# Adds gated wavelet detail, then pointwise convolution, channel layer norm, ReLU

A Trainium2 kernel in raw Bass, and a series of changes to it. Each change is traced through the code, then its result is given.

The first phase filters 128 images with banded wavelet matmuls along H and then along W, gates the detail on ACT and DVE, and stores the result in `m_dram`. The second phase walks 65 steps of eight tiles, 16 tiles to a full `trip`: PE adds the channel-mixed `x_rows` and the upsampled detail in PSUM, DVE copies the sum into `y`, ACT squares it, and PE averages the squares over channels. ACT and DVE turn each step's variance into a reciprocal root by Ln, Exp and a Newton step, PE spreads it over the partitions, DVE multiplies it into `z`, and ACT applies scale, bias and ReLU before SP stores the rows. Normalisation trails the convolution by `LAG` = 15 tiles, while `y` and `z` hold 16 tiles each. Every engine has its own queue, and explicit semaphores alone order them, including vector operations that depend on each other.

## The inputs

The reference program's inputs, by name, type and shape:

~~~text
x: float32 [2, 64, 512, 512]
L0_conv_conv_w: float32 [64, 64]
L0_conv_conv_b: float32 [64]
L0_conv_ln_w: float32 [64]
L0_conv_ln_b: float32 [64]
~~~

## The kernel

This version passes the check below.

~~~python
from contextlib import ExitStack
import concourse.bass as bass
from concourse import mybir
import numpy as np
F32 = mybir.dt.float32
F32R = mybir.dt.float32r
ALU = mybir.AluOpType
ACT = mybir.ActivationFunctionType
AX = mybir.AxisListType
B, C, H, W = 2, 64, 512, 512
P = 128
NIMG = B * C
TAPS = 8
L = (H + TAPS - 1) // 2
NB = H // P
BW = P // 2 + 3
HALF = P + 3
LAP = 2 * HALF - L
K_GATE = 0.1
LN_EPS = 1e-5
GATE_ONE = 1.0 + 1e-8 / K_GATE ** 2
MB = 88
MSTART = [0, MB, 2 * HALF - MB]
MPAD = L + 2
SEG = [(0, 172), (172, 170), (342, 170)]
SEGLOW = [0, 86, L - MB]
PAIRS = L + 1
RG = 4
TPS = B * RG
STEPS = PAIRS // RG
TRIPS = STEPS // 2
WCOLS = 2 * RG
VB = 4
LOW = P // VB // 2
M_LAG = 3
Z_LAG = 5
LAG = 2 * TPS - 1
def filter_bands():
    lo = np.array([0.23037781330885523, 0.7148465705525415, 0.6308807679295904, -0.02798376941698385,
                   -0.18703481171888114, 0.030841381835986965, 0.032883011666982945,
                   -0.010597401784997278], dtype=np.float32)
    hi = (lo * np.array([-1.0, 1.0] * 4, dtype=np.float32))[::-1]
    full = np.zeros((2, L, H), np.float32)
    for f, taps in enumerate((lo, hi)):
        for n in range(L):
            for k in range(TAPS):
                i = 2 * n - (TAPS - 2) + k
                i = -1 - i if i < 0 else 2 * H - 1 - i if i >= H else i
                full[f, n, i] += taps[k]
    bands = np.zeros((P, NB, 2, BW), np.float32)
    for q in range(NB):
        bands[:, q] = full[:, q * BW - 3 * q:q * BW - 3 * q + BW, q * P:(q + 1) * P].transpose(2, 0, 1)
    return bands
def lerp(n):
    s = (n + 0.5) * L / H - 0.5
    i = int(np.floor(s))
    f = s - i
    return i, (0.0 if i < 0 else 1.0 if i + 1 >= L else 1.0 - f), (1.0 if i < 0 else 0.0 if i + 1 >= L else f)
def column_upsampler():
    up = np.zeros((MB, W), np.float32)
    for (w0, n), low in zip(SEG, SEGLOW):
        for w in range(w0, w0 + n):
            i, a, b = lerp(w)
            for k, v in ((i, a), (i + 1, b)):
                if v:
                    up[k - low, w] = v
    return up
def first_row(pair):
    return (8097 * pair - 2000) // 4096
def row_weights():
    f = np.zeros((2, C, PAIRS, 2), np.float32)
    seen = np.zeros(H, int)
    for pair in range(PAIRS):
        for g in range(2):
            h = tile_row(pair) + g
            i, a, b = lerp(h)
            if i + 1 == pair:
                seen[h] += 1
                f[0, :, pair, g], f[1, :, pair, g] = -a, -b
    assert (seen == 1).all()
    return f.reshape(P, 2 * PAIRS)
def tile_row(pair):
    return 0 if pair == 0 else H - 2 if pair == PAIRS - 1 else first_row(pair)
def selectors():
    p = np.arange(P)
    mean = np.zeros((P, TPS // VB, P // VB), np.float32)
    spread = np.zeros((P, TPS, P), np.float32)
    for v in range(TPS // VB):
        for at in (0, LOW):
            mean[p, v, at + 2 * v + p // C] = 1.0 / C
    for t in range(TPS):
        for at in (0, LOW):
            spread[at + P // VB * (t % VB) + 2 * (t // VB) + p // C, t, p] = 1.0
    minus_low = -(p % (P // VB) >= LOW).astype(np.float32)[:, None]
    return mean, spread, minus_low
def build(nc, x, conv_wt, conv_b, ln_w, ln_b, c_bands, c_up, c_rows, c_mean, c_spread, c_low, out):
    m_dram = nc.dram_tensor("m_scratch", (NIMG, MPAD, L), F32, kind="Internal").ap()
    x_img = x.rearrange("b c (q p) w -> (b c) p q w", p=P)
    x_rows_of = x.rearrange("b c h w -> b h c w")
    out_rows_of = out.rearrange("b c h w -> b h c w")
    with ExitStack() as ctx:
        def sb(name, shape, dt=F32):
            return ctx.enter_context(nc.sbuf_tensor(name, shape, dt))
        def sem(name):
            return ctx.enter_context(nc.semaphore(name))
        bands = sb("bands", [P, NB, 2, BW])
        up_in = sb("up_in", [MB, W])
        up_w = sb("up_w", [MB, W], F32R)
        rows_f = sb("rows_f", [P, 2 * PAIRS])
        mean_sel = sb("mean_sel", [P, TPS // VB, P // VB])
        spread_sel = sb("spread_sel", [P, TPS, P], F32R)
        minus_low = sb("minus_low", [P, 1])
        gate_one = sb("gate_one", [P, 1])
        ln_eps = sb("ln_eps", [P, 1])
        zero_row = sb("zero_row", [P, L])
        w_t = sb("w_t", [P, C])
        w_sum = sb("w_sum", [P, 1])
        w_cent = sb("w_cent", [P, C])
        w_blk = sb("w_blk", [P, 2, C])
        b_rows = sb("b_rows", [P, C])
        b_sum = sb("b_sum", [P, 1])
        b_col = sb("b_col", [P, 1])
        b_cent = sb("b_cent", [P, 1])
        lnw_col = sb("lnw_col", [P, 1])
        lnb_col = sb("lnb_col", [P, 1])
        rec = sb("rec", [MB, 2, 3, L])
        resid = sb("resid", [MB, 3, L])
        scaled = sb("scaled", [MB, 3, L])
        x_rows = sb("x_rows", [P, 2, B, RG, W])
        m_out = sb("m_out", [MB, 2, 3, L])
        m_rows = sb("m_rows", [P, 2, B, RG, L])
        w_rows = sb("w_rows", [P, 2, WCOLS, C])
        q_hi = sb("q_hi", [MB, 2, 3, P], F32R)
        q_lo = sb("q_lo", [MB, 2, 3, P], F32R)
        y_sq = sb("y_sq", [P, 2 * VB, W])
        y = sb("y", [P, 2, TPS, W])
        z = sb("z", [P, 2, TPS, W])
        def part(tensor, rows, at, shape):
            dims = [chr(ord("a") + i) for i in range(len(tensor.shape) - 1)]
            flat = tensor[:].rearrange(f"p {' '.join(dims)} -> p ({' '.join(dims)})")
            n = int(np.prod(shape))
            to = [chr(ord("a") + i) for i in range(len(shape))]
            ap = flat[0:rows, at:at + n].rearrange(f"p ({' '.join(to)}) -> p {' '.join(to)}",
                                                   **dict(zip(to[:-1], shape[:-1])))
            return ap, at + n
        x_in, _ = part(y, P, 0, (2, NB, W))
        hfilt, _ = part(x_rows, P, 2 * TPS * W - 2 * NB * 2 * 2 * HALF, (2, NB, 2, 2 * HALF))
        spread_in, _ = part(x_rows, P, 0, (TPS, P))
        sq, _ = part(y_sq, MB, 0, (3, 2, L))
        uv, at = part(z, MB, 0, (2, 3, 2, L))
        det, at = part(z, MB, at, (2, 3, L))
        energy, at = part(z, MB, at, (3, L))
        logd, _ = part(z, MB, at, (3, L))
        var = sb("var", [P, W])
        lvar = sb("lvar", [P, W])
        r_try = sb("r_try", [P, W])
        vr = sb("vr", [P, W])
        vrr = sb("vrr", [P, W])
        rstd = sb("rstd", [P, W])
        r_hi = sb("r_hi", [P, W], F32R)
        r_parts = sb("r_parts", [P, 2, W], F32R)
        banks = ctx.enter_context(nc.psum_tensor("banks", [P, 8, 512], F32))
        bands_in = sem("bands_in")
        const_in = sem("const_in")
        cleared = sem("cleared")
        pads_out = sem("pads_out")
        dve_chain = sem("dve_chain")
        ready = sem("ready")
        x_landed = [sem(f"x_landed{i}") for i in range(2)]
        m_stored = [sem(f"m_stored{i}") for i in range(2)]
        h_done = sem("h_done")
        h_act = sem("h_act")
        h_dve = sem("h_dve")
        folded = sem("folded")
        w_done = sem("w_done")
        uv_done = sem("uv_done")
        sq_done = sem("sq_done")
        det_done = sem("det_done")
        energy_done = sem("energy_done")
        log_done = sem("log_done")
        rec_done = sem("rec_done")
        resid_done = sem("resid_done")
        scaled_done = sem("scaled_done")
        m_done = sem("m_done")
        xr_landed = [[sem(f"xr_landed{i}{b}") for b in range(B)] for i in range(2)]
        mr_landed = [[sem(f"mr_landed{i}{b}") for b in range(B)] for i in range(2)]
        z_stored = [sem(f"z_stored{b}") for b in range(B)]
        wr_done = sem("wr_done")
        q_done = sem("q_done")
        qhi_done = sem("qhi_done")
        q_copied = sem("q_copied")
        y_done = sem("y_done")
        ysq_done = sem("ysq_done")
        y_copied = sem("y_copied")
        v_done = sem("v_done")
        var_done = sem("var_done")
        lvar_done = sem("lvar_done")
        rtry_done = sem("rtry_done")
        vr_done = sem("vr_done")
        vrr_done = sem("vrr_done")
        rstd_done = sem("rstd_done")
        rhi_done = sem("rhi_done")
        r_done = sem("r_done")
        bc_done = sem("bc_done")
        norm_done = sem("norm_done")
        relu_done = [sem(f"relu_done{b}") for b in range(B)]
        NCONST = 10
        WREADY = 1
        block = ctx.enter_context(nc.Block())
        def h_bank(col_block):
            pair = banks[:, 2 * (col_block % 2):2 * (col_block % 2) + 2, 0:2 * HALF]
            return pair.rearrange("p h (f n) -> p h f n", f=2)
        def w_bank(row_block):
            return banks[0:MB, 4 + 2 * (row_block % 2):6 + 2 * (row_block % 2), 0:L]
        def q_bank(t):
            return banks[0:MB, t % 2, 0:3 * P].rearrange("p (s m) -> p s m", s=3)
        def y_bank(t):
            return banks[:, 2 + t % 2, :]
        def v_bank(step):
            return banks[:, 4 + step % 2, :]
        def z_tile(k):
            return z[:, k // TPS % 2, k % TPS, :]
        def bc_bank(t):
            return banks[:, 6 + t % 2, :]
        @block.sync
        def _(sp):
            def load_image(i, u):
                sp.dma_start(x_in[:, u], x_img[i]).then_inc(x_landed[u], 16)
            sp.dma_start(bands[:], c_bands).then_inc(bands_in, 16)
            load_image(0, 0)
            for dst, src in ((up_in[:], c_up), (rows_f[:], c_rows),
                             (mean_sel[:], c_mean), (spread_in, c_spread), (minus_low[:], c_low)):
                sp.dma_start(dst, src).then_inc(const_in, 16)
            sp.dma_start(w_t[:], bass.AP(conv_wt.tensor, 0, [[0, 2], [C, C], [1, C]])).then_inc(const_in, 16)
            for col, src in ((b_col, conv_b), (lnw_col, ln_w), (lnb_col, ln_b)):
                sp.dma_start(col[:], bass.AP(src.tensor, 0, [[0, 2], [1, C], [1, 1]])).then_inc(const_in, 16)
            sp.dma_start(b_rows[:], bass.AP(conv_b.tensor, 0, [[0, P], [1, C]])).then_inc(const_in, 16)
            sp.wait_ge(cleared, 1)
            sp.dma_start(m_dram[:, 0, :], zero_row[:]).then_inc(pads_out, 16)
            sp.dma_start(m_dram[:, MPAD - 1, :], zero_row[:]).then_inc(pads_out, 16)
            load_image(1, 1)
            def store_m(i2, u):
                sp.wait_ge(m_done, 2 * i2 + u + 1)
                for k, at, rows, n in ((0, 0, MB, 0), (1, 0, P - MB, MB),
                                       (1, HALF - MB, L - MB - P, P), (2, 0, MB, L - MB)):
                    sp.dma_start(m_dram[2 * i2 + u, 1 + n:1 + n + rows, :],
                                 m_out[at:at + rows, u, k, :]).then_inc(m_stored[u], 16)
            def images(p, store=True):
                for u in range(2):
                    sp.wait_ge(h_done, 8 * p + NB * u - NB)
                    load_image(2 * p + u, u)
                    if store:
                        store_m(p - M_LAG, u)
            for p in range(1, M_LAG):
                images(p, store=False)
            with sp.Fori(M_LAG, NIMG // 2) as p:
                images(p)
            def load_x(step, u, t):
                b, r = t // RG, t % RG
                pair = RG * step + r
                low = tile_row(pair) if isinstance(step, int) else first_row(pair)
                if not (isinstance(step, int) and step < 2):
                    sp.wait_ge(y_done, TPS * step - 2 * TPS + t + 1)
                sp.dma_start(x_rows[:, u, b, r, :], x_rows_of[b, bass.ds(low, 2)]).then_inc(xr_landed[u][b], 16)
            def load_m(step, u, b):
                if not (isinstance(step, int) and step < 2):
                    sp.wait_ge(q_done, TPS * step - 2 * TPS + RG * b + RG)
                for s in range(2):
                    src = m_dram[b * C:(b + 1) * C, bass.ds(RG * step + s, RG), :]
                    sp.dma_start(m_rows[s * C:(s + 1) * C, u, b], src).then_inc(mr_landed[u][b], 16)
            def store_z(step, u, j):
                b, r = j % B, j // B
                t = RG * b + r
                sp.wait_ge(relu_done[b], 16 * RG * step + 16 * (r + 1))
                sp.wait_ge(z_stored[b], 16 * RG * step + 16 * (r + 1))
                low, rows = first_row(RG * step + r), slice(0, P)
                if isinstance(step, int):
                    low = tile_row(RG * step + r)
                    if RG * step + r == PAIRS - 1:
                        low, rows = H - 1, slice(C, P)
                n = (rows.stop - rows.start) // C
                sp.dma_start(out_rows_of[b, bass.ds(low, n)], z[rows, u, t, :]).then_inc(z_stored[b], 16)
            for t in range(RG):
                load_x(0, 0, t)
            sp.wait_ge(pads_out, 32)
            for u in range(2):
                sp.wait_ge(m_stored[u], 4 * 16 * (C // 2))
            for u in range(2):
                load_m(u, u, 0)
            for i2 in range(NIMG // 2 - M_LAG, NIMG // 2 - 1):
                for u in range(2):
                    store_m(i2, u)
            sp.wait_ge(w_done, 3 * (NIMG - 1))
            for t in range(RG, TPS):
                load_x(0, 0, t)
            sp.wait_ge(w_done, 3 * NIMG)
            for t in range(TPS):
                load_x(1, 1, t)
            for u in range(2):
                store_m(NIMG // 2 - 1, u)
            for u in range(2):
                sp.wait_ge(m_stored[u], 4 * 16 * (NIMG // 2))
            for u in range(2):
                load_m(u, u, 1)
            def step(n, u, store=True):
                for t in range(TPS):
                    if store:
                        store_z(n - Z_LAG, (u - Z_LAG) % 2, t)
                    if t % RG == 0:
                        load_m(n, u, t // RG)
                    load_x(n, u, t)
            for n in range(2, 6):
                step(n, n % 2, store=(n >= Z_LAG))
            with sp.Fori(3, TRIPS) as p:
                for u in range(2):
                    step(2 * p + u, u)
            step(STEPS - 1, 0)
            for n in range(STEPS - Z_LAG, STEPS):
                for j in range(TPS):
                    store_z(n, n % 2, j)
            for b in range(B):
                sp.wait_ge(z_stored[b], 16 * PAIRS + 16)
        @block.tensor
        def _(pe):
            def h_filters(i2, u, first=False):
                pe.wait_ge(x_landed[u], 16 * i2 + 16)
                for q in range(NB):
                    if not (first and q < 2):
                        done = 8 * i2 + NB * u + q - 1
                        pe.wait_ge(h_act, done)
                        pe.wait_ge(h_dve, done)
                    o = h_bank(q)
                    for k in range(NB):
                        n = 64 * (k % 2)
                        last = nc.tensor.matmul(o[:, k // 2, :, n:n + BW], x_in[:, u, k, q * P:(q + 1) * P],
                                                bands[:, k], start=(k % 2 == 0), stop=(k % 2 == 1),
                                                skip_group_check=True)
                    last.then_inc(h_done, 1)
            def w_filters(i2, u, first=False):
                pe.wait_ge(folded, 2 * i2 + u + 1)
                for k in range(3):
                    if not (first and k < 2):
                        done = 6 * i2 + 3 * u + k - 1
                        pe.wait_ge(uv_done, done)
                    o = w_bank(3 * u + k)
                    for f in range(2):
                        for q in range(NB):
                            last = nc.tensor.matmul(o[:, f, 64 * q:64 * q + BW],
                                                    hfilt[:, u, q, 1 - f, MSTART[k]:MSTART[k] + MB],
                                                    bands[:, q, f, :], start=(q == 0), stop=(q == NB - 1),
                                                    skip_group_check=True)
                    last.then_inc(w_done, 1)
            pe.wait_ge(bands_in, 16)
            h_filters(0, 0, first=True)
            h_filters(0, 1)
            w_filters(0, 0, first=True)
            h_filters(1, 0)
            w_filters(0, 1)
            with pe.Fori(1, NIMG // 2 - 1) as p:
                h_filters(p, 1)
                w_filters(p, 0)
                h_filters(p + 1, 0)
                w_filters(p, 1)
            h_filters(NIMG // 2 - 1, 1)
            w_filters(NIMG // 2 - 1, 0)
            w_filters(NIMG // 2 - 1, 1)
            def conv_m(p, k):
                p, k = p + k // (2 * TPS), k % (2 * TPS)
                u, b, r = k // TPS, k % TPS // RG, k % RG
                if r == 0:
                    pe.wait_ge(mr_landed[u][b], 2 * 16 * p + 2 * 16)
                if k % TPS == 0:
                    pe.wait_ge(wr_done, 2 * p + u + 1)
                if not (isinstance(p, int) and p == 0 and k < 2):
                    pe.wait_ge(q_copied, 2 * TPS * p + k - 1)
                for s in range(3):
                    last = nc.tensor.matmul(q_bank(k)[:, s, :], m_rows[:, u, b, r, SEGLOW[s]:SEGLOW[s] + MB],
                                            w_rows[:, u, 2 * r:2 * r + 2, :].rearrange("p g c -> p (g c)"),
                                            start=True, stop=True)
                last.then_inc(q_done, 1)
            def conv(p, k):
                u, b, r = k // TPS, k % TPS // RG, k % RG
                if r == 0:
                    pe.wait_ge(xr_landed[u][b], 16 * RG * p + 16 * RG)
                if not (isinstance(p, int) and p == 0 and k < 2):
                    pe.wait_ge(y_copied, 2 * TPS * p + k - 1)
                o = y_bank(k)
                nc.tensor.matmul(o, w_blk[:].rearrange("p g c -> p (g c)"), x_rows[:, u, b, r, :],
                                 start=True, stop=False, skip_group_check=True)
                pe.wait_ge(q_copied, 2 * TPS * p + k + 1)
                for s, (w0, n) in enumerate(SEG):
                    for part in (q_hi, q_lo):
                        last = nc.tensor.matmul(o[:, w0:w0 + n], part[:, k % 2, s, :], up_w[:, w0:w0 + n],
                                                start=False, stop=(s == 2 and part is q_lo), skip_group_check=True)
                last.then_inc(y_done, 1)
            def variances(p, k):
                u, v = (k % (2 * TPS)) // TPS, k % TPS // VB
                pe.wait_ge(ysq_done, 2 * TPS * p + k + VB)
                if v == 0 and not (isinstance(p, int) and p == 0):
                    pe.wait_ge(var_done, 2 * p + k // TPS - 1)
                for t in range(VB):
                    rows = slice(P // VB * t, P // VB * (t + 1))
                    last = nc.tensor.matmul(v_bank(u)[rows, :], mean_sel[:, v, :], y_sq[:, (k + t) % (2 * VB), :],
                                            start=(v == 0), stop=(v == TPS // VB - 1))
                last.then_inc(v_done, 1)
            def spread(p, k):
                u, t = (k % (2 * TPS)) // TPS, k % TPS
                if t == 0:
                    pe.wait_ge(r_done, 2 * p + k // TPS + 1)
                if not (isinstance(p, int) and p == 0 and k < 2):
                    pe.wait_ge(norm_done, 2 * TPS * p + k - 1)
                nc.tensor.matmul(bc_bank(k), spread_sel[:, t, :], r_parts[:, u, :],
                                 start=True, stop=True).then_inc(bc_done, 1)
            def trip(p, first=False, last=False):
                tiles = TPS if last else 2 * TPS
                for k in range(tiles):
                    if k % VB == 2 and not (first and k == 2):
                        variances(p, k - 2 - VB)
                    if not (last and k == tiles - 1):
                        conv_m(p, k + 1)
                    if k >= LAG:
                        spread(p, k - LAG)
                    elif not first:
                        spread(p - 1, k - LAG + 2 * TPS)
                    conv(p, k)
            pe.wait_ge(ready, WREADY)
            for bank_user in (h_act, h_dve):
                pe.wait_ge(bank_user, NB * NIMG)
            pe.wait_ge(uv_done, 3 * NIMG)
            conv_m(0, 0)
            trip(0, first=True)
            trip(1)
            with pe.Fori(2, TRIPS) as p:
                trip(p)
            trip(TRIPS, last=True)
            variances(TRIPS, TPS - VB)
            for k in range(TPS - LAG, TPS):
                spread(TRIPS, k)
        @block.scalar
        def _(act):
            nc.scalar.preload_act_table_set("natural_log_exp_and_others")
            act.wait_ge(cleared, 1)
            def copy_h(i2, u, q):
                act.wait_ge(h_done, 8 * i2 + NB * u + q + 1)
                if q == 0 and not (isinstance(i2, int) and i2 == 0):
                    act.wait_ge(w_done, 6 * i2 + 3 * u - 3)
                nc.scalar.copy(hfilt[:, u, q, :, 0:HALF], h_bank(q)[:, 0]).then_inc(h_act, 1)
            def copy_uv(i2, u, k):
                act.wait_ge(w_done, 6 * i2 + 3 * u + k + 1)
                if k == 0 and not (isinstance(i2, int) and i2 == 0):
                    act.wait_ge(det_done, 2 * i2 + u - 1)
                    act.wait_ge(sq_done, 2 * i2 + u - 1)
                nc.scalar.copy(uv[:, u, k], w_bank(3 * u + k)).then_inc(uv_done, 1)
            def squares(i2, u):
                act.wait_ge(uv_done, 6 * i2 + 3 * u + 3)
                if not (isinstance(i2, int) and i2 == 0 and u == 0):
                    act.wait_ge(energy_done, 2 * i2 + u)
                nc.scalar.activation(sq, uv[:, u], ACT.Square, scale=1.0 / K_GATE).then_inc(sq_done, 1)
            def log(i2, u):
                act.wait_ge(energy_done, 2 * i2 + u + 1)
                if not (isinstance(i2, int) and i2 == 0 and u == 0):
                    act.wait_ge(rec_done, 2 * i2 + u)
                nc.scalar.activation(logd, energy, ACT.Ln, bias=gate_one[0:MB, :]).then_inc(log_done, 1)
            def exp(i2, u):
                act.wait_ge(log_done, 2 * i2 + u + 1)
                if not (isinstance(i2, int) and i2 == 0):
                    act.wait_ge(m_done, 2 * i2 + u - 1)
                nc.scalar.activation(rec[:, u], logd, ACT.Exp, scale=-1.0).then_inc(rec_done, 1)
            def step(i2, u, before=True, after=True):
                n2, b2, v = i2 + u, i2 - 1 + u, 1 - u
                for q in range(NB):
                    if after:
                        copy_h(n2, v, q)
                    if before and q == 1:
                        squares(b2, v)
                for k in range(3):
                    copy_uv(i2, u, k)
                    if before and k == 0:
                        log(b2, v)
                    if before and k == 1:
                        exp(b2, v)
            for q in range(NB):
                copy_h(0, 0, q)
            step(0, 0, before=False)
            step(0, 1)
            step(1, 0)
            step(1, 1)
            with act.Fori(2, NIMG // 2 - 1) as p:
                step(p, 0)
                step(p, 1)
            step(NIMG // 2 - 1, 0)
            step(NIMG // 2 - 1, 1, after=False)
            squares(NIMG // 2 - 1, 1)
            log(NIMG // 2 - 1, 1)
            exp(NIMG // 2 - 1, 1)
            def copy_q(p, k):
                act.wait_ge(q_done, 2 * TPS * p + k + 1)
                if not (isinstance(p, int) and p == 0 and k < 2):
                    act.wait_ge(y_done, 2 * TPS * p + k - 1)
                nc.scalar.copy(q_hi[:, k % 2], q_bank(k)).then_inc(qhi_done, 1)
            def square_y(p, k):
                act.wait_ge(y_copied, 2 * TPS * p + k + 1)
                if k % VB == 0 and not (isinstance(p, int) and p == 0 and k < 2 * VB):
                    act.wait_ge(v_done, 2 * TPS // VB * p + k // VB - 1)
                nc.scalar.activation(y_sq[:, k % (2 * VB), :], y[:, k // TPS, k % TPS, :], ACT.Square
                                     ).then_inc(ysq_done, 1)
            def first_rsqrt(n, u, first):
                act.wait_ge(v_done, TPS // VB * n + TPS // VB)
                if not first:
                    act.wait_ge(rstd_done, n)
                nc.scalar.activation(lvar[:], v_bank(u), ACT.Ln, bias=ln_eps[:]).then_inc(lvar_done, 1)
                act.wait_ge(lvar_done, n + 1)
                nc.scalar.activation(r_try[:], lvar[:], ACT.Exp, scale=-0.5).then_inc(rtry_done, 1)
            def relu(p, k):
                act.wait_ge(norm_done, 2 * TPS * p + k + 1)
                zt = z_tile(k)
                nc.scalar.activation(zt, zt, ACT.Relu, scale=lnw_col[:], bias=lnb_col[:]
                                 ).then_inc(relu_done[k % TPS // RG], 16)
            def trip(p, first=False, last=False):
                tiles = TPS if last else 2 * TPS
                for k in range(tiles):
                    if not (last and k == tiles - 1):
                        copy_q(p, k + 1)
                    if k % TPS == 2 and not (first and k == 2):
                        first_rsqrt(2 * p + k // TPS - 1, 1 - k // TPS, first)
                    if k >= 1:
                        square_y(p, k - 1)
                    elif not first:
                        square_y(p - 1, 2 * TPS - 1)
                    if k >= LAG:
                        relu(p, k - LAG)
                    elif not first:
                        relu(p - 1, k - LAG + 2 * TPS)
            act.wait_ge(ready, WREADY)
            copy_q(0, 0)
            trip(0, first=True)
            with act.Fori(1, TRIPS) as p:
                trip(p)
            trip(TRIPS, last=True)
            square_y(TRIPS, TPS - 1)
            first_rsqrt(STEPS - 1, 0, False)
            for k in range(TPS - LAG, TPS):
                relu(TRIPS, k)
        @block.vector
        def _(dve):
            nc.vector.memset(gate_one[:], GATE_ONE).then_inc(z_stored[0], 16)
            nc.vector.memset(ln_eps[:], LN_EPS).then_inc(z_stored[1], 16)
            nc.vector.memset(w_blk[:], 0.0)
            nc.vector.memset(zero_row[:], 0.0).then_inc(cleared, 1)
            def copy_h(i2, u, q):
                dve.wait_ge(h_done, 8 * i2 + NB * u + q + 1)
                if q == 0 and not (isinstance(i2, int) and i2 == 0):
                    dve.wait_ge(w_done, 6 * i2 + 3 * u - 3)
                nc.vector.tensor_copy(hfilt[:, u, q, :, HALF:2 * HALF], h_bank(q)[:, 1]).then_inc(h_dve, 1)
            def fold(i2, u):
                dve.wait_ge(h_act, 8 * i2 + NB * u + NB)
                dve.wait_ge(h_dve, 8 * i2 + NB * u + NB)
                both = hfilt[:, u, :, :, HALF:HALF + LAP]
                nc.vector.tensor_tensor(both, both, hfilt[:, u, :, :, HALF - LAP:HALF], ALU.add).then_inc(folded, 1)
            def detail(i2, u):
                dve.wait_ge(uv_done, 6 * i2 + 3 * u + 3)
                if not (isinstance(i2, int) and i2 == 0):
                    dve.wait_ge(scaled_done, 2 * i2 + u - 1)
                nc.vector.tensor_tensor(det[:, u], uv[:, u, :, 0, :], uv[:, u, :, 1, :], ALU.add).then_inc(det_done, 1)
            def energies(i2, u):
                dve.wait_ge(sq_done, 2 * i2 + u + 1)
                if not (isinstance(i2, int) and i2 == 0 and u == 0):
                    dve.wait_ge(resid_done, 2 * i2 + u)
                nc.vector.tensor_tensor(energy, sq[:, :, 0, :], sq[:, :, 1, :], ALU.add).then_inc(energy_done, 1)
            def gate(i2, u, part):
                n = 2 * i2 + u + 1
                if part == 0:
                    dve.wait_ge(rec_done, n)
                    nc.vector.scalar_tensor_tensor(resid[:], energy, GATE_ONE, rec[:, u],
                                                   ALU.add, ALU.mult).then_inc(resid_done, 1)
                if part == 1:
                    dve.wait_ge(resid_done, n)
                    dve.wait_ge(det_done, n)
                    nc.vector.scalar_tensor_tensor(scaled[:], resid[:], -2.0, det[:, u],
                                                   ALU.add, ALU.mult).then_inc(scaled_done, 1)
                if part == 2:
                    dve.wait_ge(scaled_done, n)
                    if not (isinstance(i2, int) and i2 == 0):
                        dve.wait_ge(m_stored[u], 4 * 16 * i2)
                    nc.vector.tensor_tensor(m_out[:, u], scaled[:], rec[:, u], ALU.mult).then_inc(m_done, 1)
            def step(i2, u, before=True, after=True):
                n2, b2, v = i2 + u, i2 - 1 + u, 1 - u
                two_before = not (isinstance(i2, int) and i2 == 0)
                for q in range(NB):
                    if after:
                        copy_h(n2, v, q)
                    if two_before and q == 1:
                        gate(i2 - 1, u, 0)
                    if before and q == 2:
                        energies(b2, v)
                if after:
                    fold(n2, v)
                if before:
                    detail(b2, v)
                if two_before:
                    gate(i2 - 1, u, 1)
                    gate(i2 - 1, u, 2)
            for q in range(NB):
                copy_h(0, 0, q)
            fold(0, 0)
            dve.wait_ge(const_in, 16 * NCONST)
            nc.vector.tensor_copy(spread_sel[:], spread_in)
            nc.vector.tensor_copy(up_w[:], up_in[:])
            nc.vector.reduce_sum(w_sum[:], w_t[:], AX.X)
            nc.vector.reduce_sum(b_sum[:], b_rows[:], AX.X).then_inc(dve_chain, 1)
            dve.wait_ge(dve_chain, 1)
            nc.vector.scalar_tensor_tensor(w_cent[:], w_sum[:].to_broadcast([P, C]), -1.0 / C, w_t[:],
                                           ALU.mult, ALU.add)
            nc.vector.scalar_tensor_tensor(b_cent[:], b_sum[:], -1.0 / C, b_col[:], ALU.mult, ALU.add
                                           ).then_inc(dve_chain, 1)
            dve.wait_ge(dve_chain, 2)
            for g in range(2):
                half = slice(g * C, (g + 1) * C)
                last = nc.vector.tensor_copy(w_blk[half, g, :], w_cent[half, :])
            last.then_inc(ready, 1)
            step(0, 0, before=False)
            step(0, 1)
            step(1, 0)
            step(1, 1)
            with dve.Fori(2, NIMG // 2 - 1) as p:
                step(p, 0)
                step(p, 1)
            step(NIMG // 2 - 1, 0)
            step(NIMG // 2 - 1, 1, after=False)
            for part in range(3):
                gate(NIMG // 2 - 1, 0, part)
            energies(NIMG // 2 - 1, 1)
            detail(NIMG // 2 - 1, 1)
            for part in range(3):
                gate(NIMG // 2 - 1, 1, part)
            def row_weights_of(p, u, first=False):
                if not first:
                    dve.wait_ge(q_done, 2 * TPS * p + TPS * u - TPS)
                f = rows_f[:, bass.ds((2 * p + u) * WCOLS, WCOLS)]
                nc.vector.tensor_tensor(w_rows[:, u], f.unsqueeze(2).to_broadcast([P, WCOLS, C]),
                                        w_cent[:].unsqueeze(1).to_broadcast([P, WCOLS, C]),
                                        ALU.mult).then_inc(wr_done, 1)
            def copy_y(p, k):
                dve.wait_ge(y_done, 2 * TPS * p + k + 1)
                if k % TPS == 0 and not (isinstance(p, int) and p == 0):
                    dve.wait_ge(ysq_done, 2 * TPS * p + k - TPS)
                nc.vector.tensor_scalar(y[:, k // TPS, k % TPS, :], y_bank(k), b_cent[:], None,
                                        ALU.add).then_inc(y_copied, 1)
            def split_q(p, k):
                dve.wait_ge(qhi_done, 2 * TPS * p + k + 1)
                if not (isinstance(p, int) and p == 0 and k < 2):
                    dve.wait_ge(y_done, 2 * TPS * p + k - 1)
                nc.vector.tensor_tensor(q_lo[:, k % 2], q_bank(k), q_hi[:, k % 2].bitcast(F32),
                                        ALU.subtract).then_inc(q_copied, 1)
            def read_variance(n, u, first):
                dve.wait_ge(lvar_done, n + 1)
                if not first:
                    dve.wait_ge(vr_done, n)
                nc.vector.tensor_scalar(var[:], v_bank(u), LN_EPS, None, ALU.add).then_inc(var_done, 1)
            def newton(n, part):
                if part == 0:
                    dve.wait_ge(rtry_done, n + 1)
                    dve.wait_ge(var_done, n + 1)
                    nc.vector.tensor_tensor(vr[:], var[:], r_try[:], ALU.mult).then_inc(vr_done, 1)
                if part == 1:
                    dve.wait_ge(vr_done, n + 1)
                    nc.vector.scalar_tensor_tensor(vrr[:], vr[:], -0.5, r_try[:],
                                                   ALU.mult, ALU.mult).then_inc(vrr_done, 1)
                if part == 2:
                    dve.wait_ge(vrr_done, n + 1)
                    nc.vector.scalar_tensor_tensor(rstd[:], vrr[:], 1.5, r_try[:],
                                                   ALU.add, ALU.mult).then_inc(rstd_done, 1)
            def split_r(n, u, part):
                if part == 0:
                    dve.wait_ge(rstd_done, n + 1)
                    if not (isinstance(n, int) and n == 0):
                        dve.wait_ge(r_done, n)
                    nc.vector.tensor_copy(r_hi[:], rstd[:]).then_inc(rhi_done, 1)
                if part == 1:
                    dve.wait_ge(rhi_done, n + 1)
                    if not (isinstance(n, int) and n < 2):
                        dve.wait_ge(bc_done, TPS * (n - 1))
                    nc.vector.scalar_tensor_tensor(r_parts[:, u, :], r_hi[:].bitcast(F32), minus_low[:], rstd[:],
                                                   ALU.mult, ALU.add).then_inc(r_done, 1)
            def normalise(p, k):
                k2, step = k % (2 * TPS), 2 * p + k // TPS
                dve.wait_ge(bc_done, 2 * TPS * p + k + 1)
                if not (isinstance(step, int) and step < 2):
                    dve.wait_ge(z_stored[k2 % TPS // RG], 16 * RG * step + 16 * (k2 % RG + 2) - 16 * 2 * RG)
                nc.vector.tensor_tensor(z_tile(k), bc_bank(k), y[:, k2 // TPS, k2 % TPS, :], ALU.mult).then_inc(norm_done, 1)
            def trip(p, first=False, last=False):
                tiles = TPS if last else 2 * TPS
                for k in range(tiles):
                    u, at = k // TPS, k % TPS
                    n = 2 * p + u - 1
                    stats = not (first and k < TPS)
                    if not (last and k == tiles - 1):
                        split_q(p, k + 1)
                    if k >= LAG:
                        normalise(p, k - LAG)
                    elif not first:
                        normalise(p - 1, k - LAG + 2 * TPS)
                    if at == 1 and not last:
                        row_weights_of(p + u, 1 - u, first and u == 0)
                    if stats and at == 3:
                        read_variance(n, 1 - u, first)
                    if stats and at == 4:
                        newton(n, 1)
                    if stats and at == 5:
                        newton(n, 2)
                    if stats and at == 6:
                        split_r(n, 1 - u, 0)
                    copy_y(p, k)
                    if stats and at == 3:
                        newton(n, 0)
                    if stats and at == 6:
                        split_r(n, 1 - u, 1)
            row_weights_of(0, 0, first=True)
            split_q(0, 0)
            trip(0, first=True)
            trip(1)
            with dve.Fori(2, TRIPS) as p:
                trip(p)
            trip(TRIPS, last=True)
            read_variance(STEPS - 1, 0, False)
            for part in range(3):
                newton(STEPS - 1, part)
            for part in range(2):
                split_r(STEPS - 1, 0, part)
            for k in range(TPS - LAG, TPS):
                normalise(TRIPS, k)
_INS = ['x', 'L0_conv_conv_w', 'L0_conv_conv_b', 'L0_conv_ln_w', 'L0_conv_ln_b']
_OUTS = [((B, C, H, W), 'float32')]
def kernel(**inputs):
    import numpy as _np
    import concourse.bacc as _bacc
    from concourse import mybir as _mybir
    from concourse.bass_utils import run_bass_kernel_spmd as _run
    nc = _bacc.Bacc("TRN2", target_bir_lowering=False, num_devices=1)
    arrays, args = {}, []
    given = [(name, inputs[name]) for name in _INS]
    given[1] = ("conv_w_transposed", _np.asarray(given[1][1]).T)
    mean, spread, minus_low = selectors()
    given += [("bands", filter_bands()), ("up", column_upsampler()), ("rows", row_weights()),
              ("mean", mean), ("spread", spread), ("minus_low", minus_low)]
    for name, a in given:
        a = _np.ascontiguousarray(a)
        arrays[f"in_{name}_dram"] = a
        args.append(nc.dram_tensor(f"in_{name}_dram", a.shape, _mybir.dt.from_np(a.dtype), kind="ExternalInput").ap())
    for i, (shape, dtype) in enumerate(_OUTS):
        dt = _mybir.dt.from_np(_np.dtype(dtype))
        args.append(nc.dram_tensor(f"out_{i}_dram", shape, dt, kind="ExternalOutput").ap())
    build(nc, *args)
    r = _run(nc, [arrays], core_ids=[0])
    got = tuple(r.results[0][f"out_{i}_dram"] for i in range(len(_OUTS)))
    return got[0]
~~~

## The check

Each version is built for the chip and then run in the instruction-level simulator with its race detector on. The run must end, and the outputs must be finite and agree with the reference within bounds. A version can fail by a data race (a PSUM bank conflict among them), a semaphore race, a deadlock, NaN or inf, wrong values, a read of memory that it has not written, or a refusal by the build. The simulator fills memory that was never written with NaN and refuses most reads of bytes that still belong to an earlier tile.

## Change 1, to the kernel above

~~~diff
--- before.py
+++ after.py
@@ -644,6 +644,8 @@
                 dve.wait_ge(y_done, 2 * TPS * p + k + 1)
                 if k % TPS == 0 and not (isinstance(p, int) and p == 0):
                     dve.wait_ge(ysq_done, 2 * TPS * p + k - TPS)
+                if not (isinstance(p, int) and p == 0):
+                    dve.wait_ge(norm_done, 2 * TPS * p + k - 2 * TPS + 1)
                 nc.vector.tensor_scalar(y[:, k // TPS, k % TPS, :], y_bank(k), b_cent[:], None,
                                         ALU.add).then_inc(y_copied, 1)
             def split_q(p, k):
@@ -696,25 +698,27 @@
                     stats = not (first and k < TPS)
                     if not (last and k == tiles - 1):
                         split_q(p, k + 1)
-                    if k >= LAG:
-                        normalise(p, k - LAG)
-                    elif not first:
-                        normalise(p - 1, k - LAG + 2 * TPS)
                     if at == 1 and not last:
                         row_weights_of(p + u, 1 - u, first and u == 0)
+                    if stats and at == 2:
+                        read_variance(n, 1 - u, first)
                     if stats and at == 3:
-                        read_variance(n, 1 - u, first)
+                        newton(n, 0)
                     if stats and at == 4:
                         newton(n, 1)
                     if stats and at == 5:
                         newton(n, 2)
                     if stats and at == 6:
                         split_r(n, 1 - u, 0)
+                    if k >= LAG:
+                        normalise(p, k - LAG)
+                    elif not first:
+                        normalise(p - 1, k - LAG + 2 * TPS)
+                    if stats and at == 2:
+                        newton(n, 0)
+                    if stats and at == 5:
+                        split_r(n, 1 - u, 1)
                     copy_y(p, k)
-                    if stats and at == 3:
-                        newton(n, 0)
-                    if stats and at == 6:
-                        split_r(n, 1 - u, 1)
             row_weights_of(0, 0, first=True)
             split_q(0, 0)
             trip(0, first=True)
~~~

The change places `normalise` after the first group of statistics calls, re-times `read_variance`, `newton` and `split_r` around it, and makes `copy_y` wait on `norm_done`. Two things are to be checked: whether `vr_done` rises once per step, as the waits on it assume, and whether the `rhi_done` count awaited by `split_r` part 1 comes from a part 0 issued earlier in the vector queue.

After the edit `newton(n, 0)` appears at `at == 3`, in the group ahead of `normalise`, and at `at == 2`, in the group behind it. `vr_done` therefore rises twice per step. In trip 0 the first pair falls at k = 10 and k = 11 with n = 0, and both calls write the single buffer `vr`.

Both await `rtry_done` and `var_done` at 1. The latter is raised by `read_variance`, which precedes the first write. Between the two writes stand `copy_y(0, 10)` and `split_q(0, 12)`. Their chains through `conv(0, 10)` and `copy_q(0, 12)` rest on `q_copied` at 11 and `y_copied` counts no higher than 10, all from vector work before the first write. No wait covers completion of that write, so the second write of `vr` races with it.

`split_r` part 1 stands at `at == 5` and awaits `rhi_done` at n + 1, while part 0 comes at `at == 6` behind it on the same queue. That would block the vector queue at k = 13; the repeated write at k = 11 is met first.

Verdict: it fails with a data race.

Result: the version failed with a data race.

~~~text
RaceCondition: Single-core race (core 0)
WRITE(vr) without proper synchronization with prior op WRITE(vr) which is DVE instruction #1319, but this WRITE is only synchronized with DVE instructions through #1318.
Prior Instruction I-3395 : DVE TensorTensor wait:S[var_done]>=1 out=[dt.float32@vr_set:[[512, 128], [1, 512]]] in=[dt.float32@var_set:[[512, 128], [1, 512]], dt.float32@r_try_set:[[512, 128], [1, 512]]] op=AluOpType.mult  update:S[vr_done]++1
Current Instruction I-3403 : DVE TensorTensor wait:S[var_done]>=1 out=[dt.float32@vr_set:[[512, 128], [1, 512]]] in=[dt.float32@var_set:[[512, 128], [1, 512]], dt.float32@r_try_set:[[512, 128], [1, 512]]] op=AluOpType.mult  update:S[vr_done]++1
~~~

## Change 2, to the kernel above

~~~diff
--- before.py
+++ after.py
@@ -696,10 +696,6 @@
                     stats = not (first and k < TPS)
                     if not (last and k == tiles - 1):
                         split_q(p, k + 1)
-                    if k >= LAG:
-                        normalise(p, k - LAG)
-                    elif not first:
-                        normalise(p - 1, k - LAG + 2 * TPS)
                     if at == 1 and not last:
                         row_weights_of(p + u, 1 - u, first and u == 0)
                     if stats and at == 3:
@@ -707,14 +703,16 @@
                     if stats and at == 4:
                         newton(n, 1)
                     if stats and at == 5:
-                        newton(n, 2)
-                    if stats and at == 6:
                         split_r(n, 1 - u, 0)
+                    if k >= LAG:
+                        normalise(p, k - LAG)
+                    elif not first:
+                        normalise(p - 1, k - LAG + 2 * TPS)
+                    if stats and at == 2:
+                        newton(n, 0)
+                    if stats and at == 5:
+                        split_r(n, 1 - u, 1)
                     copy_y(p, k)
-                    if stats and at == 3:
-                        newton(n, 0)
-                    if stats and at == 6:
-                        split_r(n, 1 - u, 1)
             row_weights_of(0, 0, first=True)
             split_q(0, 0)
             trip(0, first=True)
~~~

The change moves `normalise` behind the first group of statistics calls in the vector queue's `trip` and reassigns the `at` values at which `newton` and `split_r` parts run. Two things are to be checked: whether `read_variance` raises the `var_done` count that `newton(n, 0)` awaits before that call is reached, and whether a `newton(n, 2)` call supplies `rstd_done` for each step's `split_r` part 0.

`newton(n, 0)` now runs at `at == 2` and holds `dve.wait_ge(var_done, n + 1)`. The only line that raises `var_done` is in `read_variance`, still at `at == 3`, one iteration later on the same queue. In trip 0 the first such call comes at k = 10 with n = 0 and awaits `var_done` at 1, which stands at 0.

The vector queue stops there, ahead of `copy_y(0, 10)`. `y_copied` has counted tiles 0 to 9 and stays at 10. On PE, `conv(0, 12)` awaits `y_copied` at 11; on ACT, `square_y(0, 10)` awaits 11 too. `conv_m(0, 13)` was PE's last detail matmul, so `q_done` stays at 14 and SP's `load_m` for step 3, image 1, waits for 16. `read_variance(0, ...)` is queued behind the blocked `newton`, so the circle closes inside the vector queue and all four queues stall.

No `newton(n, 2)` remains in `trip`, so `split_r` part 0 at `at == 5` would await an `rstd_done` count that no call ahead of it raises. That lies at k = 13, behind the stop at k = 10.

Verdict: it deadlocks.

Result: the version deadlocked.

~~~text
DeadlockException: Deadlock detected!
simulate(): machine quiescent with 43 timeline(s) still parked — deadlock:
  core 0 I-1502: parked on DeviceAcquire { device: Engine { engine: PE, component: WAIT_STAGE }, role: OTHER, parts: DeviceParts { mask: 65535, mode: 0 } }
  core 0 I-1502: parked on SemWait { wait: SyncWait { sync_type: semaphore, id: 140, ant_name: Some("y_copied"), wait_mode: sem_ge_imm, wait_value: Some(11), wait_reg: None }, receive_overhead_ns: 29 }
  core 0 I-1504: parked on DeviceAcquire { device: Engine { engine: PE, component: WAIT_STAGE }, role: OTHER, parts: DeviceParts { mask: 65535, mode: 0 } }
  core 0 I-1505: parked on DeviceAcquire { device: Engine { engine: PE, component: WAIT_STAGE }, role: OTHER, parts: DeviceParts { mask: 65535, mode: 0 } }
[cut]
~~~

## Change 3, to the kernel above

~~~diff
--- before.py
+++ after.py
@@ -644,6 +644,8 @@
                 dve.wait_ge(y_done, 2 * TPS * p + k + 1)
                 if k % TPS == 0 and not (isinstance(p, int) and p == 0):
                     dve.wait_ge(ysq_done, 2 * TPS * p + k - TPS)
+                if not (isinstance(p, int) and p == 0):
+                    dve.wait_ge(norm_done, 2 * TPS * p + k - 2 * TPS + 1)
                 nc.vector.tensor_scalar(y[:, k // TPS, k % TPS, :], y_bank(k), b_cent[:], None,
                                         ALU.add).then_inc(y_copied, 1)
             def split_q(p, k):
@@ -696,10 +698,6 @@
                     stats = not (first and k < TPS)
                     if not (last and k == tiles - 1):
                         split_q(p, k + 1)
-                    if k >= LAG:
-                        normalise(p, k - LAG)
-                    elif not first:
-                        normalise(p - 1, k - LAG + 2 * TPS)
                     if at == 1 and not last:
                         row_weights_of(p + u, 1 - u, first and u == 0)
                     if stats and at == 3:
@@ -707,14 +705,18 @@
                     if stats and at == 4:
                         newton(n, 1)
                     if stats and at == 5:
-                        newton(n, 2)
-                    if stats and at == 6:
                         split_r(n, 1 - u, 0)
-                    copy_y(p, k)
+                    if k >= LAG:
+                        normalise(p, k - LAG)
+                    elif not first:
+                        normalise(p - 1, k - LAG + 2 * TPS)
                     if stats and at == 3:
                         newton(n, 0)
-                    if stats and at == 6:
+                    if stats and at == 4:
+                        newton(n, 2)
+                    if stats and at == 5:
                         split_r(n, 1 - u, 1)
+                    copy_y(p, k)
             row_weights_of(0, 0, first=True)
             split_q(0, 0)
             trip(0, first=True)
~~~

The change moves `normalise` behind the first statistics calls, runs `newton(n, 2)` at `at == 4` and both `split_r` parts at `at == 5`, and makes `copy_y` wait on `norm_done`. Two things are to be checked: whether earlier `normalise` calls reach the `norm_done` count that `copy_y` awaits, and whether each `newton` and `split_r` part follows the call raising the semaphore it awaits.

`copy_y(p, k)` awaits `norm_done` at 16(p - 1) + k + 1. In iteration k the queue first issues `normalise(p - 1, k + 1)`, or `normalise(p, 0)` at k = 15, so 16(p - 1) + k + 2 calls are ahead of the wait. In the last trip at k = 7, where `split_q` is skipped, the wait is 504 and 505 calls are ahead. Call 504 is `normalise(31, 7)`, the old reader of `y` tile 7, so the wait both completes and orders the overwrite.

At `at == 3`, `read_variance` raises `var_done` and `newton(n, 0)` follows it. At `at == 4`, part 1 finds `vr_done` raised by part 0, and part 2 follows part 1's `vrr_done`. At `at == 5`, `split_r` part 0 finds `rstd_done` from part 2, and part 1 follows part 0's `rhi_done`.

`read_variance` now precedes `normalise`, but its `lvar_done` comes from `first_rsqrt` one iteration earlier. At k = 2 the last `relu` before that needs `normalise(p - 1, 2)`, issued at vector iteration 1. No wait depends on work queued behind it.

Verdict: it passes the check.

Result: the version passed the check.
